# A change to a kernel

A Trainium2 kernel in raw Bass. Each change is traced through the code before it is run; then its result is given, and at the end why.

## The inputs

From the reference program:

~~~python
kernel_name = 'mk_sandwich_d1_jaxref_r4_3aec03'
~~~

The reference program's inputs, by name, type and shape:

~~~text
L0_attn_x: float32 [8, 512, 512]
L0_attn_W_DKV: float32 [512, 128]
L0_attn_b_DKV: float32 [128]
L0_attn_W_DQ: float32 [512, 128]
L0_attn_b_DQ: float32 [128]
L0_attn_W_UK: float32 [128, 512]
L0_attn_b_UK: float32 [512]
L0_attn_W_UV: float32 [128, 512]
L0_attn_b_UV: float32 [512]
L0_attn_W_UQ: float32 [128, 512]
L0_attn_b_UQ: float32 [512]
L0_attn_W_KR: float32 [512, 32]
L0_attn_b_KR: float32 [32]
L0_attn_W_QR: float32 [512, 32]
L0_attn_b_QR: float32 [32]
L0_attn_W_O: float32 [512, 512]
L0_attn_b_O: float32 [512]
L0_ffn_router_weight: float32 [16, 512]
L0_ffn_e_bias: float32 [16]
L0_ffn_w_up: float32 [16, 512, 256]
L0_ffn_w_down: float32 [16, 256, 512]
L0_ffn_shared_up: float32 [512, 1024]
L0_ffn_shared_down: float32 [1024, 512]
~~~

## The kernel

This version passes the check below. Parts that the changes do not touch are left out, as marked.

~~~python
from contextlib import ExitStack
import concourse.bass as bass
from concourse import mybir
F32 = mybir.dt.float32
F32R = mybir.dt.float32r
I32 = mybir.dt.int32
ALU = mybir.AluOpType
ACT = mybir.ActivationFunctionType
AX = mybir.AxisListType
P = 128
D = 512
B = 8
S = 512
T = B * S
NT = T // P
H = 16
HD = 32
LAT = 128
E = 16
FI = 256
SI = 1024
NTILE = (2 * T - E) // P + E
NROW = NTILE * P
EPS = 1e-5
SCALE = 1.0 / (HD ** 0.5)
class Plan:
    ENGINES = ("tensor", "vector", "scalar", "gpsimd", "sync")
    def __init__(self, new_sem):
        self.new_sem = new_sem
        self.queue = {e: [] for e in self.ENGINES}
        self.sem = {e: new_sem("s_" + e) for e in self.ENGINES}
        self.count = {e: 0 for e in self.ENGINES}
        self.dma_sem = {}
        self.dma_count = {}
        self.at = {}
    def op(self, engine, fn, waits=(), done=None):
        self.queue[engine].append((fn, tuple(waits), done is not None and (self.sem[engine], 1)))
        if done is not None:
            self.count[engine] += 1
            self.at[done] = (self.sem[engine], self.count[engine])
    def dma(self, engine, sem, copies, waits=(), done=None):
        if sem not in self.dma_sem:
            self.dma_sem[sem] = self.new_sem("d_" + sem)
            self.dma_count[sem] = 0
        for n, fn in enumerate(copies):
            self.queue[engine].append((fn, tuple(waits) if n == 0 else (), (self.dma_sem[sem], 16)))
            self.dma_count[sem] += 16
        if done is not None:
            self.at[done] = (self.dma_sem[sem], self.dma_count[sem])
    def last(self, name):
        out = []
        for e in ("tensor", "vector", "scalar", "gpsimd"):
            if self.count[e]:
                self.at[f"{name} {e}"] = (self.sem[e], self.count[e])
                out.append(f"{name} {e}")
        for s, c in self.dma_count.items():
            self.at[f"{name} {s}"] = (self.dma_sem[s], c)
            out.append(f"{name} {s}")
        return out
    def run(self, engine, eng):
        reached = {}
        for fn, waits, inc in self.queue[engine]:
            for w in waits:
                if w is None:
                    continue
# ... lines 66 to 73 left out
    def __init__(self, n):
        self.n, self.k, self.held = n, 0, [None] * n
    def next(self, reader):
        i = self.k % self.n
        self.k += 1
        before, self.held[i] = self.held[i], reader
        return i, before
class Carve:
    def __init__(self, room):
        self.room, self.at = room, 0
    def __call__(self, shape, dtype=F32):
# ... lines 85 to 96 left out
def placer(nc, stack, tag):
    n = [0]
    def place(shape, dtype=F32):
        n[0] += 1
        return stack.enter_context(nc.sbuf_tensor(f"{tag}{n[0]}", shape, dtype))[:]
    return place
def variance(pl, tag, mv, w, waits):
    pl.op("vector", lambda e: e.tensor_scalar(w[:, 0, :], mv[:, :, 1], EPS, None, ALU.add), waits, f"{tag} ve")
def root(pl, tag, w):
    pl.op("scalar", lambda e: e.activation(w[:, 1, :], w[:, 0, :], ACT.Sqrt), [f"{tag} ve"], f"{tag} sq")
def inverse_root(pl, tag, w):
    ve, s0, r0, t, r = (w[:, i, :] for i in range(5))
    pl.op("vector", lambda e: e.reciprocal(r0, s0), [f"{tag} sq"], f"{tag} r0")
    pl.op("vector", lambda e: e.tensor_tensor(t, r0, r0, ALU.mult), [f"{tag} r0"], f"{tag} t1")
    pl.op("vector", lambda e: e.tensor_tensor(t, t, ve, ALU.mult), [f"{tag} t1"], f"{tag} t2")
    pl.op("vector", lambda e: e.tensor_scalar(t, t, -0.5, 1.5, ALU.mult, ALU.add), [f"{tag} t2"], f"{tag} t3")
    pl.op("vector", lambda e: e.tensor_tensor(r, r0, t, ALU.mult), [f"{tag} t3"], f"{tag} rstd")
def quick_root(pl, tag, w, steps):
    ve, t, r = w[:, 0, :], w[:, 1, :], w[:, 4, :]
    if 0 in steps:
# ... lines 117 to 124 left out
def offset(pl, tag, mv, w):
    pl.op("vector", lambda e: e.scalar_tensor_tensor(out=w[:, 3, :], in0=mv[:, :, 0], scalar=-1.0, in1=w[:, 4, :],
                                                     op0=ALU.mult, op1=ALU.mult), [f"{tag} rstd"], f"{tag} off")
def nested(pl, waits, engines):
    for n in engines:
        pl.queue[n].append((lambda e: e.nop(), tuple(waits), False))
def loader(pl):
    def raw(a):
        return a.bitcast(F32) if a.dtype == F32R else a
    def load(eng, sem, pairs, done, waits=()):
        pl.dma(eng, sem, [lambda e, o=o, i=i: e.dma_start(raw(o), raw(i)) for o, i in pairs], waits, done)
    return load
def program(nc, ins, out):
    x_d = ins["L0_attn_x"].rearrange("b (t p) d -> b p t d", p=P)
    out_d = out.rearrange("b s d -> (b s) d")
    dram = lambda n, shape: nc.dram_tensor(n, shape, F32).ap()
    x1_d, h_d, sh_d = (dram(n, [T, D]) for n in ("x1_scratch", "h_scratch", "sh_scratch"))
# ... lines 142 to 144 left out
    with ExitStack() as ctx:
        pl = Plan(lambda name: ctx.enter_context(nc.semaphore(name)))
        sb = lambda n, s: ctx.enter_context(nc.sbuf_tensor(n, s, F32))
        ident = sb("ident", [P, P])
        lg = sb("lg", [P, NT, E])
        banks = [ctx.enter_context(nc.psum_tensor(f"bank{i}", [P, S], F32)) for i in range(8)]
# ... lines 151 to 163 left out
        def _(e):
            pl.run("tensor", e)
        @block.vector
        def _(e):
            pl.run("vector", e)
        @block.scalar
        def _(e):
            pl.run("scalar", e)
        @block.gpsimd
        def _(e):
            pl.run("gpsimd", e)
        @block.sync
        def _(e):
            pl.run("sync", e)
def attention(pl, ins, tile, ahead, banks, ident, lg, x_d, x1_d, h_d, hT_d, kq_d):
    NG = 4
    NU = B * NG
    NP = 8
    RS = 3
# ... lines 183 to 185 left out
    KR = tile([P, 2, 4, S], F32R)
    pt = tile([P, NP, S])
    QR = tile([P, 2, 2, S], F32R)
# ... lines 189 to 220 left out
    mx = tile([P, 4, 4])
# ... lines 222 to 225 left out
    SC, MX, MS, CT = banks[0:2], banks[2:5], banks[5:7], banks[7]
    ms, mxr, scr, ptr = Ring(2), Ring(3), Ring(2), Ring(NP)
    load = loader(pl)
# ... lines 229 to 247 left out
    def front_load(b):
        if b < B:
            load("sync", "x", [(xt[:], x_d[b])], f"x {b}", [f"xT {b - 1}"])
    def front_norm(b):
        t = f"n{b}"
        def stat(half):
            for i in (2 * half, 2 * half + 1):
                pl.op("vector", lambda e, i=i: e.bn_stats(stats[:, i, :], xt[:, i, :]), [f"x {b} {i}" if b == 0 else f"x {b}"],
                      f"{t} st{i}")
            for i in (2 * half, 2 * half + 1):
                pl.op("vector", lambda e, i=i: e.bn_aggr(mv[:, i, :], stats[:, i, :]), [f"{t} st{i}"], f"{t} mv{i}")
            if half:
                variance(pl, t, mv, rw, [f"{t} mv{i}" for i in range(4)])
        def apply(half):
            for i in (2 * half, 2 * half + 1):
                pl.op("scalar", lambda e, i=i: e.activation(xt[:, i, :], xt[:, i, :], ACT.Identity, bias=rw[:, 3, i:i + 1],
                                                            scale=rw[:, 4, i:i + 1]), [f"{t} off"], f"xn {b} {i}")
        def spread(*steps):
            quick_root(pl, t, rw, steps)
            if 2 in steps:
                offset(pl, t, mv, rw)
        return [lambda: stat(0), lambda: stat(1), lambda: spread(0), lambda: spread(1), lambda: spread(2), lambda: apply(0), lambda: apply(1)]
    def front_transpose(b, k):
        ev = f"xnT {b} {k}"
        m, free = ms.next(ev)
        for i in range(4):
            pl.op("tensor", lambda e, i=i: e.transpose(MS[m][:, i * P:(i + 1) * P], xt[:, i, k * P:(k + 1) * P], ident[:]),
                  [free, f"xn {b} {i}", "ident"], f"xTp {b} {k}" if i == 3 else None)
        if k == 3:
            pl.at[f"xT {b}"] = pl.at[f"xTp {b} 3"]
        pl.op("scalar", lambda e: e.copy(xnT[:, k, :], MS[m][:]), [f"xTp {b} {k}", b and f"r {b - 1}" or None], ev)
# ... lines 279 to 294 left out
        used = [f"stack {NG * (b - 2) + 3}", f"KR {b - 2}"] if b >= 2 else []
# ... lines 296 to 302 left out
    def front_v(b, i):
        ev = f"v {b} {i}"
        m, free = ms.next(ev)
        mm = f"v {b} mm" if i == 3 else f"vm {b} {i}"
        pl.op("tensor", lambda e: e.matmul(MS[m][:], ckv[:, i * P:(i + 1) * P], wuv[:], start=True, stop=True),
              [free, f"ckv {b}", "w2"], mm)
        pl.op("scalar", lambda e: e.copy(v[:, b % 2, i, :], MS[m][:]),
              [mm] + ([f"pv {NG * (b - 2) + 3} 3"] if b >= 2 else []), ev)
# ... lines 311 to 335 left out
    def top(u, j, i):
        z = u % RS
        m, free = mxr.next(f"mx {u} {j} {i}")
        pl.op("tensor", lambda e: e.matmul(MX[m][:], Qc[:, z, j, i * P:(i + 1) * P], Kc[:, z, j, :], start=True, stop=True),
              [free, f"stack {u}"], f"mxm {u} {j} {i}")
        pl.op("vector", lambda e: e.tensor_reduce(mx[:, i, j:j + 1], MX[m][:], AX.X, ALU.max),
              [f"mxm {u} {j} {i}", u and f"mtp {u - 1}" or None], f"mx {u} {j} {i}")
    def top_rows(u):
        b = u // NG
        m, free = ms.next(f"m {u}")
        for i in range(4):
            pl.op("tensor", lambda e, i=i: e.transpose(MS[m][0:4, i * P:(i + 1) * P], mx[:, i, :], ident[:]),
                  [free, f"mx {u} 3 3"], f"mtp {u}" if i == 3 else None)
        pl.op("scalar", lambda e: e.mul(QR[64:68, b % 2, u % 2, :], MS[m][0:4, :], -1.0),
              [f"mtp {u}", u >= 2 and f"sc {u - 2} 3 3" or None], f"m {u}")
# ... lines 351 to 354 left out
        last = f"sc {u} {i} {j}"
# ... lines 356 to 359 left out
        p, used = ptr.next((f"pv {u} {i}", f"ac {u} {max(i, 1)} {j}"))
# ... lines 361 to 368 left out
    def values(u, i):
        b, g = u // NG, u % NG
        for j in range(4):
            h = 4 * g + j
            p = held[u, i, j]
            pl.op("tensor", lambda e, p=p, j=j, h=h: e.matmul(CT[HD * j:HD * j + HD, :], v[:, b % 2, i, h * HD:h * HD + HD],
                                                              pt[:, p, :], start=i == 0, stop=i == 3),
                  [f"ex {u} {i} {j}", f"v {b} {i}", u and f"ctxc {u - 1}" or None], f"pv {u} {i}" if j == 3 else None)
    def normalise(u):
        b, g = u // NG, u % NG
        def total():
            m, free = ms.next(f"rd {u}")
            for j in range(4):
                pl.op("tensor", lambda e, j=j: e.matmul(MS[m][HD * j:HD * j + HD, :], ones[:], acc[:, j, :], start=True, stop=True),
                      [free, f"ac {u} 3 {j}", "ones"], f"den {u}" if j == 3 else None)
            pl.op("scalar", lambda e: e.copy(rden, MS[m][:]), [f"den {u}", u and f"cx {u - 1}" or None], f"rd {u}")
        def part(n):
            cut = slice(n * P, (n + 1) * P)
            pl.op("vector", lambda e: e.reciprocal(rden[:, cut], rden[:, cut]), [f"rd {u}"], f"rden {u} {n}")
            if n == 3:
                pl.op("gpsimd", lambda e: e.tensor_tensor(ctxT[:, g, :], ctxT[:, g, :], rden, ALU.mult),
                      [f"ctxc {u}", f"rden {u} {n}"], f"cx {u}")
        return [total] + [lambda n=n: part(n) for n in range(4)]
    def keep(u):
        b, g = u // NG, u % NG
        pl.op("scalar", lambda e: e.copy(ctxT[:, g, :], CT[:]), [f"pv {u} 3", b and f"o {b - 1}" or None], f"ctxc {u}")
# ... lines 395 to 397 left out
        mm = f"o {b}" if i == 3 else f"om {b} {i}"
# ... lines 399 to 406 left out
    def again(b):
        old = [f"x1s {b - 1}", f"h {b - 1} 3"] if b else ["KR sel 1"]
        load("sync", "x2", [(xb[:], x_d[b])], f"x2 {b}", old)
    def norm(b, part):
# ... lines 411 to 419 left out
        def apply(half):
# ... lines 421 to 431 left out
            if half and part:
                load("sync", "h2s", [(hv[b], yb[:])], f"h2s {b}", [f"h {b} 3"])
        def spread(*steps):
            quick_root(pl, f"l{b} {part}", nrw[:, part], steps)
            if 2 in steps:
                offset(pl, f"l{b} {part}", nmv[:, part], nrw[:, part])
# ... lines 438 to 448 left out
    def route(b):
        m, free = ms.next(f"lg {b}")
        for i in range(4):
            for k in range(4):
                pl.op("tensor", lambda e, i=i, k=k: e.matmul(MS[m][:, i * E:(i + 1) * E], hs[:, k, i * P:(i + 1) * P],
                                                             rwT[:, k, :], start=k == 0, stop=k == 3),
                      [free, f"hT {b} {k}", "w3"], f"lgm {b}" if i == 3 and k == 3 else None)
        pl.op("vector", lambda e: e.tensor_copy(lg[:, 4 * b:4 * b + 4, :], MS[m][:, 0:4 * E].rearrange("p (t e) -> p t e", e=E)),
              [f"lgm {b}"], f"lg {b}")
    def after(b):
        return ([lambda i=i: project(b, i) for i in range(4)], norm(b, 0), norm(b, 1),
                [lambda k=k: turn(b, k) for k in range(4)] + [lambda: route(b)])
    def before(b):
        return ([lambda k=k: front_transpose(b, k) for k in range(4)],
                [lambda w=w: front_proj(b, w) for w in ("kv", "q", "r")], [lambda i=i: front_v(b, i) for i in range(4)])
    def mixed(a, b):
        out = []
        for i in range(max(len(a), len(b))):
            out += a[i:i + 1] + b[i:i + 1]
        return out
# ... lines 469 to 494 left out
    for u in range(NU):
# ... lines 496 to 501 left out
        if g < 3:
            other = before(b + 1)[g] if b + 1 < B else []
        else:
            other = front_norm(b + 2) if b + 2 < B else []
# ... lines 506 to 510 left out
        for step in range(16):
            i, j = divmod(step, 4)
            scores(u, i, j)
            while nt < len(tops) and nt < (step + 1) * 4 // 3 + 1:
                top(u + 1, *tops[nt])
                nt += 1
# ... lines 517 to 521 left out
            if step == 14 and tops:
                top_rows(u + 1)
            while nf < len(fill) and step and nf * 15 < len(fill) * step:
                fill[nf]()
                nf += 1
    values(NU - 1, 3)
    keep(NU - 1)
    again(B - 1)
    return normalise(NU - 1) + sum(after(B - 1), [])
WEIGHTS = 4 * FI + 2 * D
PLACES = [(e_ + 7) % E for e_ in range(E)]
def ffn_room(tile):
# ... lines 534 to 536 left out
    aT = tile([P, 8, S])
    ar = tile([P, 2, S])
    so = tile([P, 2, D])
    w = tile([P, E, WEIGHTS])
    te = tile([1, NTILE + 1], I32)
    sl1 = tile([P, NT], I32)
    sl2 = tile([P, NT], I32)
# ... lines 544 to 546 left out
    row = tile([P, P])
    slots = [(tile([P, NT]), tile([P, NT])) for _ in range(2)]
    idx = tile([P, NTILE], I32)
    return su, hT, sd, aT, ar, so, w, te, sl1, sl2, g1, g2, tok, row, slots, idx
def split_room(tile, R=8):
    sul = tile([P, 4, SI], F32R)
# ... lines 553 to 555 left out
    aTh = tile([P, 8, S], F32R)
    ar = tile([P, 2, S])
    sq = tile([P, 2, S])
    suh = tile([P, 4, SI], F32R)
    sdh = tile([P, 8, D], F32R)
# ... lines 561 to 565 left out
    rw = tile([P, R, 5, 1])
    return (sul, raw, hTh, sdl, aTh, ar, sq, suh, sdh, hTl, aTl), (ya, yc, x1, sh, stats, mv, rw)
def second_room(tile):
    tile([P, 9 * 4 * S])
    return tile([P, 4, SI]), tile([P, 8, D])
def first_loads(pl, ins, su, raw, hT_d):
    load = loader(pl)
    return {
        4 * B - 3: lambda: load("sync", "su", [(su, ins["L0_ffn_shared_up"].rearrange("(k p) n -> p k n", p=P))], "su",
                                [f"r {B - 1}", f"xT {B - 1}"]),
        4 * B - 2: lambda: load("sync", "hT0", [(raw, hT_d[0])], "hT2 0", [f"pv {4 * B - 5} 3", "hTs 0"]),
    }
def shared_expert(pl, load, ins, first, su, sd, parts, second, UP, DN, hT_d):
    sul, raw, hTh, sdl, aTh, ar, sq, suh, sdh, hTl, aTl = parts
    su2, sd2 = second
    LAST = NTILE - 1
    upr, dnr, arr = Ring(2), Ring(2), Ring(2)
    begun = [f"sc {4 * B - 1} 3 3", f"pv {4 * B - 1} 3", f"stack {4 * B - 1}", f"kq {4 * B - 1}", f"ac {4 * B - 1} 3 3",
             f"ex {4 * B - 1} 3 3", f"mx {4 * B - 1} 3 3"]
    passed = [f"ed {LAST}", f"ear {LAST}", f"yo {LAST}", f"yps {LAST - 1}", f"yps {LAST}"]
    word = ("high", "low")
    suv = ins["L0_ffn_shared_up"].rearrange("(k p) n -> p k n", p=P)
    sdv = ins["L0_ffn_shared_down"].rearrange("(k p) n -> p k n", p=P)
    since = lambda b: begun if b == 0 else passed if b == first else []
    def split(name, high, low, whole, waits):
        pl.op("scalar", lambda e: e.copy(high, whole), waits, f"{name} high")
        pl.op("vector", lambda e: e.tensor_tensor(low, whole, high, ALU.subtract), [f"{name} high"], f"{name} low")
    def split_h(b):
        for k in range(4):
            split(f"h{b} {k}", hTh[:, k, :], hTl[:, k, :], raw[:, k, :], [f"hT2 {b}", b and f"up {b - 1} 7" or None] + since(b))
        if b + 1 < B:
            load("sync", "hT0", [(raw, hT_d[b + 1])], f"hT2 {b + 1}", [f"h{b} {k} low" for k in range(4)] + [f"hTs {b + 1}"])
    def split_up(i):
        cut = slice(i * P, (i + 1) * P)
        split(f"su {i}", suh[:, :, cut], sul[:, :, cut], su[:, :, cut], ["su"] + begun)
    def split_down(k):
        split(f"sd {k}", sdh[:, k, :], sdl[:, k, :], sd[:, k, :], ["sd"] + begun)
    def reload():
        for n in range(4):
            cut = slice(2 * n * P, 2 * (n + 1) * P)
            load("sync", f"su2{n}", [(su2[:, :, cut], suv[:, :, cut])], f"su2 {n}", passed)
        load("sync", "sd2", [(sd2, sdv)], "sd2", passed)
    def round_up(i):
        cut = slice(i * P, (i + 1) * P)
        pl.op("scalar", lambda e: e.copy(suh[:, :, cut], su2[:, :, cut]), [f"su2 {i // 2}"], f"su2 {i} high")
    def round_down(k):
        pl.op("scalar", lambda e: e.copy(sdh[:, k, :], sd2[:, k, :]), ["sd2"], f"sd2 {k} high")
    def products(bank, left, right, waits, done, turn):
        pairs = sorted([(a, c, k) for a, c in ((0, 0), (0, 1), (1, 0)) for k in range(len(left))], key=turn)
        total = len(pairs)
        for n, (a, c, k) in enumerate(pairs):
            pl.op("tensor", lambda e, a=a, c=c, k=k, n=n: e.matmul(bank[:], left[k][a], right[k][c], start=n == 0, stop=n == total - 1),
                  waits(a, c, k), done if n == total - 1 else None)
    def run(b, step, take):
        ups, downs = (split_up, split_down) if b == 0 else (round_up, round_down)
        fresh = b in (0, first)
        part = lambda w, i, a: f"{w}2 {i} high" if b >= first and a == 0 else f"{w} {i} {word[a]}"
        if fresh:
            ups(0)
            split_h(b)
        for i in range(8):
            if fresh and i + 1 < 8:
                ups(i + 1)
            m, free = upr.next(f"ar {b} {i}")
            cut = slice(i * P, (i + 1) * P)
            products(UP[m], [(suh[:, k, cut], sul[:, k, cut]) for k in range(4)], [(hTh[:, k, :], hTl[:, k, :]) for k in range(4)],
                     lambda a, c, k: [free, part("su", i, a), f"h{b} {k} {word[c]}"] + since(b),
                     f"up {b} {i}", lambda x: x[0] == 0 if b == first else 0)
            r, used = arr.next(f"sq {b} {i}")
            pl.op("scalar", lambda e, m=m, r=r: e.activation(ar[:, r, :], UP[m][:], ACT.Relu), [f"up {b} {i}", used] + since(b), f"ar {b} {i}")
            old = [f"dn {b - 1} 3"] if b else []
            q = i % 2
            if i >= 2:
                last = f"aT{b} {i - 2} low"
            else:
                last = f"sos {b - 1} {i + 2}" if 0 < b <= first else f"aT{b - 1} {i + 6} low" if b else None
            pl.op("scalar", lambda e, r=r, i=i: e.activation(aTh[:, i, :], ar[:, r, :], ACT.Square), [f"ar {b} {i}"] + old + since(b),
                  f"aT{b} {i} high")
            pl.op("scalar", lambda e, r=r, q=q: e.activation(sq[:, q, :], ar[:, r, :], ACT.Square), [f"ar {b} {i}", last] + since(b),
                  f"sq {b} {i}")
            pl.op("vector", lambda e, q=q, i=i: e.tensor_tensor(aTl[:, i, :], sq[:, q, :], aTh[:, i, :], ALU.subtract),
                  [f"sq {b} {i}", f"aT{b} {i} high"] + old, f"aT{b} {i} low")
            if fresh and i >= 2:
                downs(i - 2)
            step(i)
        if fresh:
            downs(6)
            downs(7)
        if b + 1 < B and b + 1 != first:
            split_h(b + 1)
        for i in range(4):
            m, free = dnr.next(f"so {b} {i}")
            cut = slice(i * P, (i + 1) * P)
            products(DN[m], [(aTh[:, k, cut], aTl[:, k, cut]) for k in range(8)], [(sdh[:, k, :], sdl[:, k, :]) for k in range(8)],
                     lambda a, c, k: [free, f"aT{b} {k} {word[a]}", part("sd", k, c)], f"dn {b} {i}", lambda x: x[2])
            step(8 + i)
            take(b, i, DN[m])
    return run, reload
def feed_forward(pl, ins, room, parts, sums, second, banks, ident, lg, tail, out_d, x1_d, h_d, hT_d, sh_d, yp_d):
    FIRST = 4
    su, hT, sd, aT, ar, so, w, te, sl1, sl2, g1, g2, tok, row, slots, idx = room
    sq = parts[6]
    UP, DN, TR, T2 = banks[0:2], banks[2:4], (banks[4], banks[7]), banks[5:7]
    load = loader(pl)
    shv = sh_d.rearrange("(t p) d -> t p d", p=P)
    ypv = yp_d.rearrange("(t p) d -> t p d", p=P)
    over = [f"lg {B - 1}", f"x1s {B - 1}", f"h2s {B - 1}", f"hTs {B - 1}"]
    shared, reload = shared_expert(pl, load, ins, FIRST, su, sd, parts, second, UP, DN, hT_d)
    def store(b, i, bank):
        r = i % 2
        pl.op("scalar", lambda e: e.copy(sq[:, r, :], bank[:]),
              [f"dn {b} {i}", f"aT{b} {6 + r} low" if i < 2 else f"sos {b} {i - 2}"], f"so {b} {i}")
        load("sync", f"sos{r}", [(shv[4 * b + i], sq[:, r, :])], f"sos {b} {i}", [f"so {b} {i}"])
    def weights(engine, name, first, last, waits):
        load(engine, name, [pair for e_ in range(first, last) for pair in (
            (w[:, PLACES[e_], 0:4 * FI].rearrange("p (k n) -> p k n", n=FI), ins["L0_ffn_w_up"][e_].rearrange("(k p) n -> p k n", p=P)),
            (w[:, PLACES[e_], 4 * FI:].rearrange("p (k n) -> p k n", n=D), ins["L0_ffn_w_down"][e_].rearrange("(k p) n -> p k n", p=P)))],
            name, waits)
    load("sync", "sd", [(sd[:], ins["L0_ffn_shared_down"].rearrange("(k p) n -> p k n", p=P))], "sd", [f"sc {4 * B - 1} 3 3"])
    for f in tail[0:5]:
        f()
    early, late = choose(pl, ins, w[:, PLACES[4]:, :].rearrange("p e n -> p (e n)"), load, lg, TR, te, sl1, sl2, slots, g1, g2, over)
    def prepare():
        weights("sync", "ew0", 0, 4, over)
        load("sync", "tok", [(tok, ins["c_tok"]), (row, ins["c_row"].partition_broadcast(P))], "tok", over)
        early()
    space = w[:, PLACES[7]:, :].rearrange("p e n -> p (e n)")
    width = P + NTILE
    deep = 14
    made = []
    def spread(n):
        t, c = divmod(n, 2)
        q, r = slots[c]
        at = n % deep * width
        lhs, rhs = space[:, at:at + P], space[:, at + P:at + width]
        used = f"inv {n - deep}" if n >= deep else None
        pl.op("vector", lambda e: e.tensor_scalar(lhs, row, r[:, t:t + 1], None, ALU.is_equal), ["slots", "tok", used], f"one {n}")
        pl.op("vector", lambda e: e.tensor_scalar(rhs, row[:, 0:NTILE], q[:, t:t + 1], tok[:, t:t + 1], ALU.is_equal, ALU.mult),
              ["slots", "tok", used], f"two {n}")
        made.append(lambda: pl.op("tensor", lambda e: e.matmul(T2[0][:, 0:NTILE], lhs, rhs, start=n == 0, stop=n == 2 * NT - 1),
                                  [f"one {n}", f"two {n}"] + over, f"inv {n}"))
    def invert(first, last):
        for f in made:
            f()
        made.clear()
        for n in range(first, min(last, 2 * NT)):
            spread(n)
    pause = [lambda: None]
    beside = (tail[5:] + [prepare] + pause * 4 + [lambda: (late(), weights("gpsimd", "ew1", 4, 7, ["slots"]))] + pause * 5
              + [lambda n=n: invert(n, n + deep // 2) for n in range(0, 2 * NT + deep // 2, deep // 2)]
              + [lambda: (pl.op("vector", lambda e: e.tensor_copy(idx, T2[0][:, 0:NTILE]), [f"inv {2 * NT - 1}"], "idx"),
                          weights("gpsimd", "ew2", 7, 9, [f"inv {2 * NT - 1}"]))])
    def step(n):
        for _ in range(2 if len(beside) > 24 else 1):
            if beside:
                beside.pop(0)()
    for b in range(FIRST):
        shared(b, step, store)
    while beside:
        beside.pop(0)()
    b = FIRST - 1
    weights("sync", "ew3", 9, 11, [f"up {b} 7"])
    weights("sync", "ew4", 11, 13, [f"dn {b} 3"])
    weights("sync", "ew5", 13, 16, [f"dn {b} 3"])
    group = [0] * 4 + [1] * 3 + [2] * 2 + [3] * 2 + [4] * 2 + [5] * 3
    experts(pl, ident, load, h_d, idx, ypv, w, te, TR, T2, UP, DN, hT[:, 1], aT, ar, so,
            ["idx", f"up {b} 7"], [f"sq {b} 7", f"dn {b} 3", f"so {b} 3", f"sos {b} 2", f"sos {b} 3"],
            lambda i: [f"ew{n}" for n in range(group[min(i, E - 1)] + 1)])
    reload()
    combine(pl, load, shared, FIRST, sums, shv, x1_d, yp_d, out_d, sl1, sl2, g1, g2)
def choose(pl, ins, room, load, lg, TR, te, sl1, sl2, slots, g1, g2, over):
    n = [0]
    prev = list(over)
    def vec(fn, waits=(), done=None):
        name = done or f"choose {n[0]}"
        n[0] += 1
        pl.op("vector", fn, prev + list(waits), name)
        prev[:] = [name]
    room = Carve(room)
    tile = lambda name, shape, rows=P: room([rows] + shape)
    sc, s, msk, eq, oh1, oh2, A, cum, cu2, tmp = (tile(f"b{i}", [NT, E]) for i in range(10))
    tot = tile("tot", [NT, E])
    gs = tile("gs", [NT, 4])
    gm = tile("gm", [NT, 4])
    p4 = [tile(f"p4{i}", [NT * 4, 2]) for i in range(2)]
    q4 = [tile(f"q4{i}", [NT * 4]) for i in range(3)]
    mx = tile("mx", [NT])
    den = tile("den", [NT])
    whole = tile("whole", [NT]).bitcast(I32)
# ... lines 755 to 758 left out
    k128 = tile("k128", [NT])
    tid = tile("tid", [NTILE + 1])
    big = tile("big", [E * NT])
    tbig = tile("tbig", [NTILE + 1, E], 1)
    eb = tile("eb", [E])
    tri = tile("tri", [P])
    onesf = tile("onesf", [P])
    tef = tile("tef", [NTILE + 1], 1)
    tec = tile("tec", [NTILE + 1], 1)
    ntv = tile("ntv", [E])
    shp = [P, NT, E]
    flat = lambda a: a[:].rearrange("p t e -> p (t e)")
    def early():
        pl.op("gpsimd", lambda e: e.memset(onesf[:], 1.0), over, "onesf")
        load("sync", "cc", [(eb[:], ins["L0_ffn_e_bias"].partition_broadcast(P)), (tri[:], ins["c_tri"]),
                            (cst[:], ins["c_desc"].partition_broadcast(P)),
                            (low[:], ins["c_low"].rearrange("a b -> (a b)").partition_broadcast(P).rearrange("p (a b) -> p a b", b=4)),
                            (upp[:], ins["c_upp"].rearrange("a b -> (a b)").partition_broadcast(P).rearrange("p (a b) -> p a b", b=4)),
                            (k128[:], ins["c_k128"].partition_broadcast(P)),
                            (tid[:], ins["c_tid"].partition_broadcast(P))], "cc", over)
        pl.op("scalar", lambda e: e.activation(sc[:], lg[:], ACT.Sigmoid), prev, "sig")
        vec(lambda e: e.tensor_tensor(s[:], sc[:], eb[:].unsqueeze(1).broadcast_to(shp), ALU.add), ["sig", "cc"])
        pr = s[:].rearrange("p t (g h c) -> p (t g) h c", g=4, c=2)
        vec(lambda e: e.tensor_tensor(p4[0][:], pr[:, :, :, 0], pr[:, :, :, 1], ALU.max))
        vec(lambda e: e.tensor_tensor(p4[1][:], pr[:, :, :, 0], pr[:, :, :, 1], ALU.min))
        vec(lambda e: e.tensor_tensor(q4[0][:], p4[0][:, :, 0], p4[0][:, :, 1], ALU.max))
        vec(lambda e: e.tensor_tensor(q4[1][:], p4[0][:, :, 0], p4[0][:, :, 1], ALU.min))
        vec(lambda e: e.tensor_tensor(q4[2][:], p4[1][:, :, 0], p4[1][:, :, 1], ALU.max))
        vec(lambda e: e.tensor_tensor(q4[1][:], q4[1][:], q4[2][:], ALU.max))
        vec(lambda e: e.tensor_tensor(gs[:].rearrange("p t g -> p (t g)"), q4[0][:], q4[1][:], ALU.add))
        s44 = [P, NT, 4, 4]
        t4 = tmp[:].rearrange("p t (i j) -> p t i j", j=4)
        e4 = eq[:].rearrange("p t (i j) -> p t i j", j=4)
        gi = gs[:].unsqueeze(3).broadcast_to(s44)
        gj = gs[:].unsqueeze(2).broadcast_to(s44)
        vec(lambda e: e.tensor_tensor(t4, gj, gi, ALU.is_gt))
        vec(lambda e: e.tensor_tensor(e4, gj, gi, ALU.is_ge))
        vec(lambda e: e.tensor_tensor(t4, t4, upp[:].unsqueeze(1).broadcast_to(s44), ALU.mult))
        vec(lambda e: e.tensor_tensor(e4, e4, low[:].unsqueeze(1).broadcast_to(s44), ALU.mult))
        vec(lambda e: e.tensor_tensor(t4, t4, e4, ALU.add))
        vec(lambda e: e.tensor_reduce(gm[:], t4, AX.X, ALU.add))
        vec(lambda e: e.tensor_scalar(gm[:], gm[:], 1.5, None, ALU.is_lt))
        vec(lambda e: e.tensor_tensor(msk[:].rearrange("p t (g c) -> p t g c", c=4), s[:].rearrange("p t (g c) -> p t g c", c=4),
                                      gm[:].unsqueeze(3).broadcast_to(s44), ALU.mult))
        for oh, g in ((oh1, g1), (oh2, g2)):
            vec(lambda e: e.tensor_reduce(mx[:], msk[:], AX.X, ALU.max))
            vec(lambda e: e.tensor_tensor(eq[:], msk[:], mx[:].unsqueeze(2).broadcast_to(shp), ALU.is_equal))
            vec(lambda e: e.tensor_tensor(eq[:], eq[:], cst[:].unsqueeze(1).broadcast_to(shp), ALU.mult))
            vec(lambda e: e.tensor_reduce(mx[:], eq[:], AX.X, ALU.max))
            vec(lambda e, oh=oh: e.tensor_tensor(oh[:], eq[:], mx[:].unsqueeze(2).broadcast_to(shp), ALU.is_equal))
            vec(lambda e, oh=oh: e.tensor_tensor(tmp[:], oh[:], sc[:], ALU.mult))
            vec(lambda e, g=g: e.tensor_reduce(g[:], tmp[:], AX.X, ALU.add))
            if oh is oh1:
                vec(lambda e: e.scalar_tensor_tensor(out=msk[:], in0=oh1[:], scalar=-3.0e38, in1=msk[:], op0=ALU.mult, op1=ALU.add))
        vec(lambda e: e.tensor_tensor(den[:], g1[:], g2[:], ALU.add))
        vec(lambda e: e.tensor_scalar(den[:], den[:], 1e-20, None, ALU.add))
        vec(lambda e: e.reciprocal(den[:], den[:]))
        vec(lambda e: e.tensor_tensor(g1[:], g1[:], den[:], ALU.mult))
        vec(lambda e: e.tensor_tensor(g2[:], g2[:], den[:], ALU.mult), done="weights")
        vec(lambda e: e.tensor_tensor(A[:], oh1[:], oh2[:], ALU.add), done="A")
    def late():
        m0, m1 = 0, 1
        pl.op("tensor", lambda e: e.matmul(TR[m0][:], tri[:], flat(A), start=True, stop=True), ["A", "cc", f"ctxc {4 * B - 1}", f"mx {4 * B - 1} 3 3"], "prefix mm")
        pl.op("tensor", lambda e: e.matmul(TR[m1][:], onesf[:], flat(A), start=True, stop=True), ["A", "onesf"], "total mm")
        vec(lambda e: e.tensor_copy(flat(tot), TR[m1][:]), ["total mm"], "total")
        a, c = cum, cu2
        vec(lambda e: e.tensor_copy(flat(cum), flat(tot)))
        for sh in (1, 2, 4, 8, 16):
            vec(lambda e, a=a, c=c, sh=sh: e.tensor_tensor(c[:, sh:, :], a[:, sh:, :], a[:, :NT - sh, :], ALU.add))
            vec(lambda e, a=a, c=c, sh=sh: e.tensor_copy(c[:, :sh, :], a[:, :sh, :]))
            a, c = c, a
        bv = big[:].rearrange("p (e k) -> p e k", k=NT)
        vec(lambda e: e.tensor_tensor(bv, a[:, NT - 1, :].unsqueeze(2).broadcast_to([P, E, NT]),
                                      k128[:].unsqueeze(1).broadcast_to([P, E, NT]), ALU.is_gt))
        x, y = 0, 1
        vec(lambda e: e.tensor_reduce(ntv[:], bv, AX.X, ALU.add))
        vec(lambda e: e.tensor_scalar(ntv[:], ntv[:], 1.0, None, ALU.max))
        vec(lambda e: e.tensor_copy(nte[:, 0, :], ntv[:]))
        for sh in (1, 2, 4, 8):
            vec(lambda e, x=x, y=y, sh=sh: e.tensor_tensor(nte[:, y, sh:], nte[:, x, sh:], nte[:, x, :E - sh], ALU.add))
            vec(lambda e, x=x, y=y, sh=sh: e.tensor_copy(nte[:, y, :sh], nte[:, x, :sh]))
            x, y = y, x
        s1 = [1, NTILE + 1, E]
        vec(lambda e: e.tensor_tensor(tbig[:], nte[0:1, x, :].unsqueeze(1).broadcast_to(s1),
                                      tid[0:1, :].unsqueeze(2).broadcast_to(s1), ALU.is_le))
        vec(lambda e: e.tensor_reduce(tef[:], tbig[:], AX.X, ALU.add))
        vec(lambda e: e.tensor_scalar(tef[:], tef[:], float(E - 1), float(PLACES[0]), ALU.min, ALU.add))
        vec(lambda e: e.tensor_scalar(tec[:], tef[:], float(E), float(-E), ALU.is_ge, ALU.mult))
        vec(lambda e: e.tensor_tensor(tef[:], tef[:], tec[:], ALU.add))
        vec(lambda e: e.tensor_scalar(tef[:], tef[:], float(WEIGHTS), None, ALU.mult))
        vec(lambda e: e.tensor_copy(te[:], tef[:]), done="te")
        vec(lambda e: e.tensor_tensor(nte[:, y, :], nte[:, x, :], ntv[:], ALU.subtract))
        vec(lambda e: e.tensor_scalar(nte[:, y, :], nte[:, y, :], float(P), None, ALU.mult))
        vec(lambda e: e.tensor_tensor(flat(a), flat(a), flat(tot), ALU.subtract))
        vec(lambda e: e.tensor_tensor(a[:], a[:], nte[:, y, :].unsqueeze(1).broadcast_to(shp), ALU.add))
        vec(lambda e: e.tensor_tensor(flat(a), flat(a), TR[m0][:], ALU.add), ["prefix mm"], "prefix")
        for oh, sl, nm in ((oh1, sl1, "sl1"), (oh2, sl2, "sl2")):
            vec(lambda e, oh=oh: e.tensor_tensor(tmp[:], oh[:], a[:], ALU.mult))
            vec(lambda e: e.tensor_reduce(mx[:], tmp[:], AX.X, ALU.add))
            vec(lambda e, sl=sl: e.tensor_copy(sl[:], mx[:]), done=nm)
        for (q, r), sl in zip(slots, (sl1, sl2)):
            vec(lambda e, sl=sl: e.tensor_copy(mx[:], sl[:]))
            vec(lambda e: e.tensor_scalar(den[:], mx[:], 1.0 / P, 0.5 / P - 0.5, ALU.mult, ALU.add))
            vec(lambda e: e.tensor_copy(whole[:], den[:]))
            vec(lambda e, q=q: e.tensor_copy(q, whole[:]))
            vec(lambda e, q=q, r=r: e.scalar_tensor_tensor(out=r, in0=q, scalar=-float(P), in1=mx[:], op0=ALU.mult, op1=ALU.add))
            vec(lambda e, r=r: e.tensor_scalar(den[:], r, float(P), None, ALU.is_ge))
            vec(lambda e, r=r: e.tensor_scalar(mx[:], r, 0.0, None, ALU.is_lt))
            vec(lambda e: e.tensor_tensor(den[:], den[:], mx[:], ALU.subtract))
            vec(lambda e, q=q: e.tensor_tensor(q, q, den[:], ALU.add))
            vec(lambda e, r=r: e.scalar_tensor_tensor(out=r, in0=den[:], scalar=-float(P), in1=r, op0=ALU.mult, op1=ALU.add))
        pl.at["slots"] = pl.at[prev[0]]
    return early, late
def experts(pl, ident, load, h_d, idx, ypv, w, te, TR, T2, UP, DN, ht, room, ar, yo, start, before, loaded):
    htr, yor = Ring(4), Ring(2)
    hTt = room[:, 3:5, :]
    aT = room[:, 5, :].rearrange("p (z f) -> p z f", z=2)
    av = ar[:, :, FI:]
    ar = ar[:, :, 0:FI]
    hbuf = {}
    def fetch(i):
        k, used = htr.next(f"eT {i}")
        hbuf[i] = k
        pl.dma("gpsimd", f"ht{k}", [
            lambda e: e.indirect_dma_start(ht[:, k, :], None, h_d, bass.IndirectOffsetOnAxis(idx[:, i:i + 1], 0))],
            [used] + (start if i < 4 else []), f"ht {i}")
    for i in range(4):
        fetch(i)
    w = w.rearrange("p e n -> p (e n)")
    reg = {}
    def turn(i):
        z = i % 2
        for k in range(4):
            pl.op("tensor", lambda e, k=k: e.transpose(TR[z][:, k * P:(k + 1) * P], ht[:, hbuf[i], k * P:(k + 1) * P], ident[:]),
                  [f"ht {i}", f"hTt {i - 2}" if i >= 2 else "prefix"], f"eT {i}" if k == 3 else None)
        pl.op("scalar", lambda e: e.copy(hTt[:, z, :], TR[z][:]), [f"eT {i}"] + ([f"eu {i - 2}"] if i >= 2 else before), f"hTt {i}")
        if i + 4 < NTILE:
            fetch(i + 4)
    def up(i):
        z = i % 2
        def go(e, k):
            if k == 0:
                reg[i] = e.value_load(te[0:1, i:i + 1], min_val=0, max_val=(E - 1) * WEIGHTS)
            return e.matmul(UP[z][:, 0:FI], hTt[:, z, k * P:(k + 1) * P], w[:, bass.ds(reg[i] + k * FI, FI)],
                            start=k == 0, stop=k == 3)
        for k in range(4):
            pl.op("tensor", lambda e, k=k: go(e, k), [f"hTt {i}", "te"] + loaded(i) + ([f"ear {i - 2}"] if i >= 2 else before),
                  f"eu {i}" if k == 3 else None)
        pl.op("scalar", lambda e: e.activation(ar[:, z, :], UP[z][:, 0:FI], ACT.Relu), [f"eu {i}", f"eav {i - 2}" if i >= 2 else None],
              f"ear {i}")
        pl.op("vector", lambda e: e.tensor_tensor(av[:, z, :], ar[:, z, :], ar[:, z, :], ALU.mult),
              [f"ear {i}", f"eT2 {i - 2}" if i >= 2 else None], f"eav {i}")
    def turn2(i):
        z = i % 2
        for k in range(2):
            pl.op("tensor", lambda e, k=k: e.transpose(T2[z][:, k * P:(k + 1) * P], av[:, z, k * P:(k + 1) * P], ident[:]),
                  [f"eav {i}", f"eaT {i - 2}" if i >= 2 else "idx"], f"eT2 {i}" if k == 1 else None)
        pl.op("vector", lambda e: e.tensor_copy(aT[:, z, :], T2[z][:, 0:FI]), [f"eT2 {i}", f"ed {i - 2}" if i >= 2 else None], f"eaT {i}")
    def down(i):
        z = i % 2
        for k in range(2):
            pl.op("tensor", lambda e, k=k: e.matmul(DN[z][:], aT[:, z, k * P:(k + 1) * P], w[:, bass.ds(reg[i] + 4 * FI + k * D, D)],
                                                    start=k == 0, stop=k == 1),
                  [f"eaT {i}", f"yo {i - 2}" if i >= 2 else None], f"ed {i}" if k == 1 else None)
        r, used = yor.next(f"yps {i}")
        pl.op("scalar", lambda e: e.copy(yo[:, r, :], DN[z][:]), [f"ed {i}", used] + (before if i < 2 else []), f"yo {i}")
        load("sync", f"yps{r}", [(ypv[i], yo[:, r, :])], f"yps {i}", [f"yo {i}"])
    for i in range(NTILE + 3):
        if i < NTILE:
            turn(i)
        if 0 <= i - 1 < NTILE:
            up(i - 1)
        if 0 <= i - 2 < NTILE:
            turn2(i - 2)
        if 0 <= i - 3 < NTILE:
            down(i - 3)
def combine(pl, load, shared, first, sums, shv, x1_d, yp_d, out_d, sl1, sl2, g1, g2):
    R = 8
    LAST = NTILE - 1
    over = [f"ed {LAST}", f"yps {LAST - 1}", f"yps {LAST}"]
    ya, yc, x1, sh, stats, mv, rw = sums
    x1v = x1_d.rearrange("(t p) d -> t p d", p=P)
    outv = out_d.rearrange("(t p) d -> t p d", p=P)
    early = 4 * first
    cuts = [early * n // (B - first) for n in range(B - first + 1)]
    before = {b: list(range(cuts[b - first], cuts[b - first + 1])) for b in range(first, B)}
    order = []
    for b in range(first, B):
        order += before[b] + list(range(4 * b, 4 * b + 4))
    place = {t: n for n, t in enumerate(order)}
    def gather(n):
        if n >= NT:
            return
        t, z = order[n], n % R
        old = over + ([f"cs {order[n - R]}"] if n >= R else [])
        for w, sl in ((ya, sl1), (yc, sl2)):
            pl.dma("gpsimd", f"cg{z}", [lambda e, w=w, sl=sl: e.indirect_dma_start(
                w[:, z, :], None, yp_d, bass.IndirectOffsetOnAxis(sl[:, t:t + 1], 0))], old, f"cg {t}")
        load("sync", f"cx{z}", [(x1[:, z, :], x1v[t])], f"cxl {t}", old)
        if t < early:
            load("sync", f"csh{z}", [(sh[:, z, :], shv[t])], f"csh {t}", old)
    def add(t, base, ready):
        z = place[t] % R
        for w, g, src, wait, name in ((ya, g1, base, [ready, f"cg {t}"], f"cf {t}"), (yc, g2, sh[:, z, :], [f"cf {t}"], f"cf2 {t}")):
            old = [f"cs {order[place[t] - R]}"] if place[t] >= R else over
            pl.op("vector", lambda e, w=w, g=g, src=src: e.scalar_tensor_tensor(
                out=sh[:, z, :], in0=w[:, z, :], scalar=g[:, t:t + 1], in1=src, op0=ALU.mult, op1=ALU.add), wait + old, name)
        pl.op("vector", lambda e: e.bn_stats(stats[:, z, :], sh[:, z, :]), [f"cf2 {t}"], f"cst {t}")
        pl.op("vector", lambda e: e.bn_aggr(mv[:, z, 0, :], stats[:, z, :]), [f"cst {t}"], f"cmv {t}")
        variance(pl, f"c{t}", mv[:, z], rw[:, z], [f"cmv {t}"])
    def scale(t):
        z = place[t] % R
        root(pl, f"c{t}", rw[:, z])
        inverse_root(pl, f"c{t}", rw[:, z])
        offset(pl, f"c{t}", mv[:, z], rw[:, z])
    def finish(t):
        z = place[t] % R
        pl.op("scalar", lambda e: e.activation(sh[:, z, :], sh[:, z, :], ACT.Identity, bias=rw[:, z, 3, 0:1], scale=rw[:, z, 4, 0:1]),
              [f"c{t} off"], f"cn {t}")
        pl.op("vector", lambda e: e.tensor_tensor(x1[:, z, :], x1[:, z, :], sh[:, z, :], ALU.add),
              [f"cn {t}", f"cxl {t}"], f"co {t}")
        load("sync", f"cs{z}", [(outv[t], x1[:, z, :])], f"cs {t}", [f"co {t}"])
        gather(place[t] + R)
    added, scaled = [], []
    def settle():
        for t in scaled:
            finish(t)
        scaled[:] = added
        for t in added:
            scale(t)
        added.clear()
    side = []
    def step(n):
        settle()
        if n < 8 and n % 2 and side:
            t = side.pop(0)
            add(t, sh[:, place[t] % R, :], f"csh {t}")
            added.append(t)
    def take(b, i, bank):
        t = 4 * b + i
        z = place[t] % R
        pl.op("scalar", lambda e: e.copy(sh[:, z, :], bank[:]),
              [f"dn {b} {i}"] + ([f"cs {order[place[t] - R]}"] if place[t] >= R else over), f"so {b} {i}")
        add(t, sh[:, z, :], f"so {b} {i}")
        added.append(t)
    for n in range(R):
        gather(n)
    for b in range(first, B):
        side += before[b]
        shared(b, step, take)
    settle()
    settle()
_INS = ["L0_attn_x", "L0_attn_W_DKV", "L0_attn_b_DKV", "L0_attn_W_DQ", "L0_attn_b_DQ", "L0_attn_W_UK", "L0_attn_b_UK",
        "L0_attn_W_UV", "L0_attn_b_UV", "L0_attn_W_UQ", "L0_attn_b_UQ", "L0_attn_W_KR", "L0_attn_b_KR", "L0_attn_W_QR",
        "L0_attn_b_QR", "L0_attn_W_O", "L0_attn_b_O", "L0_ffn_e_bias", "L0_ffn_w_up",
        "L0_ffn_w_down", "L0_ffn_shared_up", "L0_ffn_shared_down"]
def _constants():
# ... lines 1016 to 1036 left out
def kernel(**inputs):
# ... lines 1038 to 1047 left out
    for n, a in given.items():
        arrays[f"in_{n}"] = a
        aps[n] = nc.dram_tensor(f"in_{n}", a.shape, mybir.dt.from_np(a.dtype), kind="ExternalInput").ap()
    out = nc.dram_tensor("out_0", (B, S, D), F32, kind="ExternalOutput").ap()
# ... lines 1052 to 1055 left out
~~~

## The check

Each version is built for the chip and then run in the instruction-level simulator with its race detector on. The run must end, and the outputs must be finite and agree with the reference within bounds. A version can fail by a data race, a semaphore race, a deadlock, NaN or inf, wrong values, a read of memory that it has not written, or a refusal by the build. The simulator fills memory that was never written with NaN and refuses most reads of bytes that still belong to an earlier tile. The race detector takes semaphore waits and drains, with what follows from them, as order. Queue order serves between TensorE's matmuls and transposes, except in the row-tile case below; on another engine it does not order a compute instruction's write after an earlier compute instruction's read, whatever the distance. It also counts as data races, when nothing orders them, two engines on one PSUM bank and 32-partition quadrant, reads included; two matmuls from different row tiles of one tiling mode into one bank and quadrant; and two Pool instructions in which different Q7 cores both read or both write the same 16 partitions, the cores being counted from each operand's start partition. A wait on an engine's compute instruction covers its earlier compute instructions. Most reads of SBUF or PSUM bytes last written under another tensor's name are refused, padding included.

## Change 1, to the kernel above

~~~diff
--- before.py
+++ after.py
@@ -582,7 +582,8 @@
     upr, dnr, arr = Ring(2), Ring(2), Ring(2)
     begun = [f"sc {4 * B - 1} 3 3", f"pv {4 * B - 1} 3", f"stack {4 * B - 1}", f"kq {4 * B - 1}", f"ac {4 * B - 1} 3 3",
              f"ex {4 * B - 1} 3 3", f"mx {4 * B - 1} 3 3"]
-    passed = [f"ed {LAST}", f"ear {LAST}", f"yo {LAST}", f"yps {LAST - 1}", f"yps {LAST}"]
+    passed = [f"ed {LAST}", f"ear {LAST}", f"yo {LAST}"]
+    written = [f"yps {LAST - 1}", f"yps {LAST}"]
     word = ("high", "low")
     suv = ins["L0_ffn_shared_up"].rearrange("(k p) n -> p k n", p=P)
     sdv = ins["L0_ffn_shared_down"].rearrange("(k p) n -> p k n", p=P)
@@ -603,8 +604,8 @@
     def reload():
         for n in range(4):
             cut = slice(2 * n * P, 2 * (n + 1) * P)
-            load("sync", f"su2{n}", [(su2[:, :, cut], suv[:, :, cut])], f"su2 {n}", passed)
-        load("sync", "sd2", [(sd2, sdv)], "sd2", passed)
+            load("sync", f"su2{n}", [(su2[:, :, cut], suv[:, :, cut])], f"su2 {n}", passed[0:1])
+        load("sync", "sd2", [(sd2, sdv)], "sd2", passed[0:1])
     def round_up(i):
         cut = slice(i * P, (i + 1) * P)
         pl.op("scalar", lambda e: e.copy(suh[:, :, cut], su2[:, :, cut]), [f"su2 {i // 2}"], f"su2 {i} high")
@@ -621,8 +622,8 @@
         fresh = b in (0, first)
         part = lambda w, i, a: f"{w}2 {i} high" if b >= first and a == 0 else f"{w} {i} {word[a]}"
         if fresh:
-            ups(0)
-            split_h(b)
+            for f in (lambda: ups(0), lambda: split_h(b))[::1 if b == 0 else -1]:
+                f()
         for i in range(8):
             if fresh and i + 1 < 8:
                 ups(i + 1)
@@ -641,7 +642,7 @@
                 last = f"sos {b - 1} {i + 2}" if 0 < b <= first else f"aT{b - 1} {i + 6} low" if b else None
             pl.op("scalar", lambda e, r=r, i=i: e.activation(aTh[:, i, :], ar[:, r, :], ACT.Square), [f"ar {b} {i}"] + old + since(b),
                   f"aT{b} {i} high")
-            pl.op("scalar", lambda e, r=r, q=q: e.activation(sq[:, q, :], ar[:, r, :], ACT.Square), [f"ar {b} {i}", last] + since(b),
+            pl.op("scalar", lambda e, r=r, q=q: e.activation(sq[:, q, :], ar[:, r, :], ACT.Square), [f"ar {b} {i}", last] + since(b) + (written if b == first else []),
                   f"sq {b} {i}")
             pl.op("vector", lambda e, q=q, i=i: e.tensor_tensor(aTl[:, i, :], sq[:, q, :], aTh[:, i, :], ALU.subtract),
                   [f"sq {b} {i}", f"aT{b} {i} high"] + old, f"aT{b} {i} low")
@@ -688,7 +689,6 @@
     def prepare():
         weights("sync", "ew0", 0, 4, over)
         load("sync", "tok", [(tok, ins["c_tok"]), (row, ins["c_row"].partition_broadcast(P))], "tok", over)
-        early()
     space = w[:, PLACES[7]:, :].rearrange("p e n -> p (e n)")
     width = P + NTILE
     deep = 14
@@ -710,13 +710,16 @@
         made.clear()
         for n in range(first, min(last, 2 * NT)):
             spread(n)
+    def groups(steps, n):
+        return [lambda c=c: [f() for f in steps[c:c + n]] for c in range(0, len(steps), n)]
     pause = [lambda: None]
-    beside = (tail[5:] + [prepare] + pause * 4 + [lambda: (late(), weights("gpsimd", "ew1", 4, 7, ["slots"]))] + pause * 5
+    beside = (tail[5:] + [prepare] + groups(early, 4) + pause + groups(late, 4) + [lambda: weights("gpsimd", "ew1", 4, 7, ["slots"])]
               + [lambda n=n: invert(n, n + deep // 2) for n in range(0, 2 * NT + deep // 2, deep // 2)]
               + [lambda: (pl.op("vector", lambda e: e.tensor_copy(idx, T2[0][:, 0:NTILE]), [f"inv {2 * NT - 1}"], "idx"),
                           weights("gpsimd", "ew2", 7, 9, [f"inv {2 * NT - 1}"]))])
+    busy = len(beside) - len(tail[5:])
     def step(n):
-        for _ in range(2 if len(beside) > 24 else 1):
+        for _ in range(2 if len(beside) > busy else 1):
             if beside:
                 beside.pop(0)()
     for b in range(FIRST):
@@ -729,17 +732,20 @@
     weights("sync", "ew5", 13, 16, [f"dn {b} 3"])
     group = [0] * 4 + [1] * 3 + [2] * 2 + [3] * 2 + [4] * 2 + [5] * 3
     experts(pl, ident, load, h_d, idx, ypv, w, te, TR, T2, UP, DN, hT[:, 1], aT, ar, so,
-            ["idx", f"up {b} 7"], [f"sq {b} 7", f"dn {b} 3", f"so {b} 3", f"sos {b} 2", f"sos {b} 3"],
+            ["idx", f"up {b} 7"], [f"dn {b} 3"], [f"sq {b} 7"], [f"so {b} 3"], [f"sos {b} 2", f"sos {b} 3"],
             lambda i: [f"ew{n}" for n in range(group[min(i, E - 1)] + 1)])
     reload()
     combine(pl, load, shared, FIRST, sums, shv, x1_d, yp_d, out_d, sl1, sl2, g1, g2)
 def choose(pl, ins, room, load, lg, TR, te, sl1, sl2, slots, g1, g2, over):
     n = [0]
     prev = list(over)
+    todo = []
+    def put(*a):
+        todo.append(lambda: pl.op(*a))
     def vec(fn, waits=(), done=None):
         name = done or f"choose {n[0]}"
         n[0] += 1
-        pl.op("vector", fn, prev + list(waits), name)
+        put("vector", fn, prev + list(waits), name)
         prev[:] = [name]
     room = Carve(room)
     tile = lambda name, shape, rows=P: room([rows] + shape)
@@ -769,14 +775,14 @@
     shp = [P, NT, E]
     flat = lambda a: a[:].rearrange("p t e -> p (t e)")
     def early():
-        pl.op("gpsimd", lambda e: e.memset(onesf[:], 1.0), over, "onesf")
-        load("sync", "cc", [(eb[:], ins["L0_ffn_e_bias"].partition_broadcast(P)), (tri[:], ins["c_tri"]),
+        put("gpsimd", lambda e: e.memset(onesf[:], 1.0), over, "onesf")
+        todo.append(lambda: load("sync", "cc", [(eb[:], ins["L0_ffn_e_bias"].partition_broadcast(P)), (tri[:], ins["c_tri"]),
                             (cst[:], ins["c_desc"].partition_broadcast(P)),
                             (low[:], ins["c_low"].rearrange("a b -> (a b)").partition_broadcast(P).rearrange("p (a b) -> p a b", b=4)),
                             (upp[:], ins["c_upp"].rearrange("a b -> (a b)").partition_broadcast(P).rearrange("p (a b) -> p a b", b=4)),
                             (k128[:], ins["c_k128"].partition_broadcast(P)),
-                            (tid[:], ins["c_tid"].partition_broadcast(P))], "cc", over)
-        pl.op("scalar", lambda e: e.activation(sc[:], lg[:], ACT.Sigmoid), prev, "sig")
+                            (tid[:], ins["c_tid"].partition_broadcast(P))], "cc", over))
+        put("scalar", lambda e: e.activation(sc[:], lg[:], ACT.Sigmoid), prev, "sig")
         vec(lambda e: e.tensor_tensor(s[:], sc[:], eb[:].unsqueeze(1).broadcast_to(shp), ALU.add), ["sig", "cc"])
         pr = s[:].rearrange("p t (g h c) -> p (t g) h c", g=4, c=2)
         vec(lambda e: e.tensor_tensor(p4[0][:], pr[:, :, :, 0], pr[:, :, :, 1], ALU.max))
@@ -818,8 +824,8 @@
         vec(lambda e: e.tensor_tensor(A[:], oh1[:], oh2[:], ALU.add), done="A")
     def late():
         m0, m1 = 0, 1
-        pl.op("tensor", lambda e: e.matmul(TR[m0][:], tri[:], flat(A), start=True, stop=True), ["A", "cc", f"ctxc {4 * B - 1}", f"mx {4 * B - 1} 3 3"], "prefix mm")
-        pl.op("tensor", lambda e: e.matmul(TR[m1][:], onesf[:], flat(A), start=True, stop=True), ["A", "onesf"], "total mm")
+        put("tensor", lambda e: e.matmul(TR[m0][:], tri[:], flat(A), start=True, stop=True), ["A", "cc", f"ctxc {4 * B - 1}", f"mx {4 * B - 1} 3 3"], "prefix mm")
+        put("tensor", lambda e: e.matmul(TR[m1][:], onesf[:], flat(A), start=True, stop=True), ["A", "onesf"], "total mm")
         vec(lambda e: e.tensor_copy(flat(tot), TR[m1][:]), ["total mm"], "total")
         a, c = cum, cu2
         vec(lambda e: e.tensor_copy(flat(cum), flat(tot)))
@@ -867,9 +873,13 @@
             vec(lambda e: e.tensor_tensor(den[:], den[:], mx[:], ALU.subtract))
             vec(lambda e, q=q: e.tensor_tensor(q, q, den[:], ALU.add))
             vec(lambda e, r=r: e.scalar_tensor_tensor(out=r, in0=den[:], scalar=-float(P), in1=r, op0=ALU.mult, op1=ALU.add))
-        pl.at["slots"] = pl.at[prev[0]]
-    return early, late
-def experts(pl, ident, load, h_d, idx, ypv, w, te, TR, T2, UP, DN, ht, room, ar, yo, start, before, loaded):
+        todo.append(lambda name=prev[0]: pl.at.update(slots=pl.at[name]))
+    early()
+    first = list(todo)
+    todo.clear()
+    late()
+    return first, todo
+def experts(pl, ident, load, h_d, idx, ypv, w, te, TR, T2, UP, DN, ht, room, ar, yo, start, before_turn, before_up, before_down, before_out, loaded):
     htr, yor = Ring(4), Ring(2)
     hTt = room[:, 3:5, :]
     aT = room[:, 5, :].rearrange("p (z f) -> p z f", z=2)
@@ -891,7 +901,7 @@
         for k in range(4):
             pl.op("tensor", lambda e, k=k: e.transpose(TR[z][:, k * P:(k + 1) * P], ht[:, hbuf[i], k * P:(k + 1) * P], ident[:]),
                   [f"ht {i}", f"hTt {i - 2}" if i >= 2 else "prefix"], f"eT {i}" if k == 3 else None)
-        pl.op("scalar", lambda e: e.copy(hTt[:, z, :], TR[z][:]), [f"eT {i}"] + ([f"eu {i - 2}"] if i >= 2 else before), f"hTt {i}")
+        pl.op("scalar", lambda e: e.copy(hTt[:, z, :], TR[z][:]), [f"eT {i}"] + ([f"eu {i - 2}"] if i >= 2 else before_turn), f"hTt {i}")
         if i + 4 < NTILE:
             fetch(i + 4)
     def up(i):
@@ -902,7 +912,7 @@
             return e.matmul(UP[z][:, 0:FI], hTt[:, z, k * P:(k + 1) * P], w[:, bass.ds(reg[i] + k * FI, FI)],
                             start=k == 0, stop=k == 3)
         for k in range(4):
-            pl.op("tensor", lambda e, k=k: go(e, k), [f"hTt {i}", "te"] + loaded(i) + ([f"ear {i - 2}"] if i >= 2 else before),
+            pl.op("tensor", lambda e, k=k: go(e, k), [f"hTt {i}", "te"] + loaded(i) + ([f"ear {i - 2}"] if i >= 2 else before_up),
                   f"eu {i}" if k == 3 else None)
         pl.op("scalar", lambda e: e.activation(ar[:, z, :], UP[z][:, 0:FI], ACT.Relu), [f"eu {i}", f"eav {i - 2}" if i >= 2 else None],
               f"ear {i}")
@@ -919,9 +929,9 @@
         for k in range(2):
             pl.op("tensor", lambda e, k=k: e.matmul(DN[z][:], aT[:, z, k * P:(k + 1) * P], w[:, bass.ds(reg[i] + 4 * FI + k * D, D)],
                                                     start=k == 0, stop=k == 1),
-                  [f"eaT {i}", f"yo {i - 2}" if i >= 2 else None], f"ed {i}" if k == 1 else None)
+                  [f"eaT {i}"] + ([f"yo {i - 2}"] if i >= 2 else before_down), f"ed {i}" if k == 1 else None)
         r, used = yor.next(f"yps {i}")
-        pl.op("scalar", lambda e: e.copy(yo[:, r, :], DN[z][:]), [f"ed {i}", used] + (before if i < 2 else []), f"yo {i}")
+        pl.op("scalar", lambda e: e.copy(yo[:, r, :], DN[z][:]), [f"ed {i}", used] + (before_out if i < 2 else []), f"yo {i}")
         load("sync", f"yps{r}", [(ypv[i], yo[:, r, :])], f"yps {i}", [f"yo {i}"])
     for i in range(NTILE + 3):
         if i < NTILE:
~~~

### Trace

1. The hunks, in order.
- a. `passed` loses the two `yps` waits, which become `written`; touches every user of `since(first)`.
- b. The `su2`/`sd2` loads wait only on `ed 78` (NTILE = 8176 // 128 + 16 = 79, LAST = 78).
- c. For b = first = 4, `split_h(4)` is queued before `round_up(0)`; touches `hTh`, `hTl`, `suh`.
- d. The `sq` writes of b = 4 wait on `written`.
- e. `early()` leaves `prepare`.
- f. `groups`, a new `beside`, and `busy` in place of 24.
- g. `before` is split into four lists for `experts`.
- h. `choose` defers its ops into `todo`; `sig` is put with `prev`; `slots` is set by a deferred lambda.
- i. `experts`: `hTt` copy, `eu`, `ed`, `yo` each take one list; touches `aT` room, UP, DN, `so`.

2. The deferred `sig` op. `put` stores `a`, which holds the list object `prev` itself, not a copy: `put("scalar", ..., prev, "sig")`. `pl.op` freezes the waits with `tuple(waits)` only when it is called. Before the change that call came inside `early()`, when `prev` equalled `over`. Now `choose` runs `early()` and `late()` to the end before it returns, and each `vec` does `prev[:] = [name]`. The `vec` ops themselves are safe, since `prev + list(waits)` builds a new list at put time.

3. What does `prev` hold when the `sig` lambda fires? Count the `vec` calls. Early: 1 + 7 + 8 = 16, then 8 for `oh1`, 7 for `oh2`, 6 closing, so 37 (names 0 to 36); with the memset, load and `sig`, 40 entries, 10 groups. Late: 2 + 10 + 4 + 8 + 7 + 5 + 6 + 20 = 62, names 37 to 98; with two matmuls and the `slots` lambda, 65 entries, 17 groups. The last `vec` has no `done`, so `prev == ["choose 98"]`. The sigmoid is the third entry of early group 0 and is queued with the single wait `choose 98`.

4. Is `choose 98` resolvable? `op` stores names; `run` walks them after the whole plan is built, and `pl.at["choose 98"]` is set when late group 16 is popped. So the name exists and maps to a count of `s_vector`. The lookup lines of `run` are left out; forward names are plainly carried as strings until then.

5. Follow the chain. `choose 0` is `tensor_tensor(s, sc, eb)` with waits `over + ["sig", "cc"]`. `choose 1` waits on `choose 0`, and so on through `prev` to `A`, `total`, `te`, `prefix`, `sl1`, `sl2`, up to `choose 98`. So `sig` waits on `choose 98`, which waits transitively on `choose 0`, which waits on `sig`. Queue order agrees: VectorE holds at `choose 0` and never reaches the increment that ScalarE needs. The Trainium skill, page "PSUM — Partial Sum Buffer", states that the ScalarE and VectorE queues are strict FIFO, so nothing behind either stalled instruction runs. The cycle is certain on every schedule.

6. When does it bite? `tail` is normalise (5) plus `after(7)`: 4 projections, two `norm` lists, 5 turn/route entries; `tail[5:]` and `prepare` are popped two per step while `len(beside) > busy`. `busy` = 1 + 10 + 1 + 17 + 1 + 11 + 1 = 42 (inverts: range(0, 71, 7) has 11). Early group 0 therefore lands within shared batches 0 or 1. Everything from `experts` onward is queued behind the stall on each compute engine.

7. Can something fail before the stall? The order within `tail[5:]` is unchanged, and each op keeps its named waits. The `ms` ring is advanced in the same relative order by the tail, and the shared expert uses its own rings `upr`, `dnr`, `arr`. For b = 0 the slice step is 1, so `ups(0)` then `split_h(0)` as before. The `over` wait on `sig` is lost, but the sigmoid never starts. The `onesf` memset and the `cc` load take `over`, a list that is never mutated (`prev = list(over)` is a copy). One point rests on unseen lines: UP and DN are banks 0 to 3, and the tail's banks in `project` and `turn` are left out; the printed tail ops use MS, banks 5 and 6, through `ms.next`.

8. What keeps running after the stall? TensorE stops at its next wait on a ScalarE `ar` or `high` event. The sync queue issues loads until a wait on a stalled engine, for example `sos` waiting on `so`, or `ew3` waiting on `up 3 7`. `reload` sits on sync behind the `yps` stores, which wait on `yo`, so the weakened `passed[0:1]` wait is never reached. GpSimd stops at `ew1`, waiting on `slots`.

9. The `slots` lambda binds `name=prev[0]` at definition, "choose 98", and runs right after that op in the same group; the alias is right.

10. The later hunks, briefly, as if reached. `hTt 0` overwrites the `aT` room and waits `dn 3 3`, the last TensorE reader of the shared activations. `eu 0` writes UP and waits `sq 3 7`, a ScalarE event later than `ar 3 7`, which covers the UP readers. `ed 0` and `ed 1` write DN and wait `so 3 3`, covering both banks. `yo 0/1` wait `sos 3 2`, `sos 3 3`, the DMA readers of `sq`. For the reload, the sync queue has itself passed `yo 78` for the last store; whether `su2` and `sd2` overlap `so`, still read by `yps 77/78`, depends on `ffn_room`, `second_room` and `program`, partly left out. `round_up(0)` now follows `split_h(4)` on ScalarE, whose ops wait `passed`. None of this executes.

11. Weighing. The aliased `prev` gives `sig` a wait on `choose 98` while `choose 0` waits on `sig`: a cycle between ScalarE and VectorE on every schedule, met during the first shared batches. The narrowed waits of hunks a to d, g and i lie after it in every queue. A race ahead of the stall is possible only through unseen lines and ranks well below. The forecast is a deadlock at the sigmoid.

Verdict before the run: it deadlocks (chance of passing: 2 in 100).

### Result

The version deadlocked.

~~~text
DeadlockException: Deadlock detected!
simulate(): machine quiescent with 52 timeline(s) still parked — deadlock:
  core 0 I-13395: parked on SemWait { wait: SyncWait { sync_type: semaphore, id: 102, ant_name: Some("s_scalar"), wait_mode: sem_ge_imm, wait_value: Some(936), wait_reg: None }, receive_overhead_ns: 11 }
  core 0 I-17319: parked on SemWait { wait: SyncWait { sync_type: semaphore, id: 101, ant_name: Some("s_vector"), wait_mode: sem_ge_imm, wait_value: Some(1409), wait_reg: None }, receive_overhead_ns: 8 }
  core 0 I-19700: parked on SemWait { wait: SyncWait { sync_type: semaphore, id: 101, ant_name: Some("s_vector"), wait_mode: sem_ge_imm, wait_value: Some(1409), wait_reg: None }, receive_overhead_ns: 8 }
[cut]
~~~

## Trying a fix

Steps 2 to 5 found this fault: `sig` keeps the live list `prev`, hence waits on `choose 98`. The cut message fits: I-13395 awaits `s_scalar` 936, I-17319 and I-19700 await `s_vector` 1409; mapping those counts to names would need left-out lines. `list(prev)` freezes `over` when `sig` is put.

~~~diff
--- before.py
+++ after.py
@@ -783,5 +783,5 @@
                             (k128[:], ins["c_k128"].partition_broadcast(P)),
                             (tid[:], ins["c_tid"].partition_broadcast(P))], "cc", over))
-        put("scalar", lambda e: e.activation(sc[:], lg[:], ACT.Sigmoid), prev, "sig")
+        put("scalar", lambda e: e.activation(sc[:], lg[:], ACT.Sigmoid), list(prev), "sig")
         vec(lambda e: e.tensor_tensor(s[:], sc[:], eb[:].unsqueeze(1).broadcast_to(shp), ALU.add), ["sig", "cc"])
         pr = s[:].rearrange("p t (g h c) -> p (t g) h c", g=4, c=2)
~~~

When `sig` is put, `prev` still equals `over`, so the copy restores its old waits and the cycle through `choose 0` is gone. Every other deferred wait list is new or never mutated. The risk is a fault that the stall hid: the `experts` lists or the `ed 78` wait of the reload. The printed readers of UP, DN, `aT`, `ar` and `so` appear covered, and `su2` and `sd2` likely lie clear of `so`. No new semaphore or space is needed. Chance of passing: 87 in 100.

The patched version passed the check.

The run confirms that freezing the list is enough: the patch cures the fault, adds no order beyond the old `over` waits, and gives up none of the change. No other place shows the slip. The narrowed waits passed together, so no hunk is proven alone. That `su2` and `sd2` lie clear of `so` was a guess at left-out room lines. The patched version was not run on a chip.

## Why change 1 failed

The rule comes from the code: a deferred op takes its waits when the lambda fires, because `put(*a)` keeps the list object and `Plan.op` freezes it with `tuple(waits)` only then. In the passing kernel `pl.op` ran at once inside `early()`, while `prev` still equalled `over`. A chip would hang too (not run): the waits are circular in the code, and the Trainium skill, page "Debugging Trainium Hangs", lists unsatisfiable semaphore waits as a cause.

The trace in hindsight. Steps 2, 3 and 5 decided it, by the real cause; 37, 62, 79 and 42 recount correctly.

Step 4 is false in "set when late group 16 is popped": `choose 98` is entry 63 of 65, counted from 0, so group 15. Step 9 is false in "in the same group": the `slots` lambda is entry 64, alone in group 16; the alias stays right.

Step 4 (lookup in `run`), step 6 (`norm` lengths), step 7 (`project`, `turn`) and step 10 (room overlap) rested on left-out lines. The pass shows that the names resolve. No second fault was named and none showed: the patched version keeps the narrowed waits, which clears them together, for the simulator only.

To carry over. When a change defers plan calls into lambdas, check every argument that is a list mutated in place later, such as `prev`, and work out what it holds when the lambda fires. A wait list read late can name an event that itself depends on the waiting op.
